# A change to a kernel

A Trainium2 kernel in Tile for eight cores. Each change is traced through the code before it is run; then its result is given, and at the end why.

## The inputs

From the reference program:

~~~python
kernel_name = 'mk_conv_seq_d1_conv_nchw256_4bc06a'
_drawn_inputs = setup_float32
def setup_float32(seed: int = 0):
    np.random.seed(seed)
    _w = jnp.asarray
    def _rec_inputs():
        import jax
        import jax.numpy as jnp
        _gk = jax.random.key(0)
        x = 7.22e-05 + 1 * jax.random.normal(jax.random.fold_in(_gk, 1), (32, 256, 32, 32), jnp.float32)
        return x
    x = _rec_inputs()
    def _L0_conv_setup():
        import jax, jax.numpy as jnp
        import numpy as np
        T_FRAME = 8
        BN_EPS = 1e-05
        def _conv1x1(x_flat, w, b):
            return jnp.einsum('oc,ncp->nop', w, x_flat) + b[None, :, None]
        key = jax.random.key(0)
        ks = jax.random.split(key, 9)
        N, C, H, W = (32, 256, 32, 32)
        scale = 1.0 / np.sqrt(C)
        return {'x': jax.random.normal(ks[0], (N, C, H, W), dtype=jnp.float32), 'w1': jax.random.normal(ks[1], (C, C), dtype=jnp.float32) * scale, 'b1': jax.random.normal(ks[2], (C,), dtype=jnp.float32) * 0.01, 'w2': jax.random.normal(ks[3], (C, C), dtype=jnp.float32) * scale, 'b2': jax.random.normal(ks[4], (C,), dtype=jnp.float32) * 0.01, 'w0': jax.random.normal(ks[5], (C, C), dtype=jnp.float32) * scale, 'b0': jax.random.normal(ks[6], (C,), dtype=jnp.float32) * 0.01, 'gamma': jax.random.normal(ks[7], (C,), dtype=jnp.float32) * 0.1 + 1.0, 'beta': jax.random.normal(ks[8], (C,), dtype=jnp.float32) * 0.01}
    _L0_conv_all = _L0_conv_setup()
    _L0_conv_in = {k: v for k, v in _L0_conv_all.items() if k in ('w1', 'b1', 'w2', 'b2', 'w0', 'b0', 'gamma', 'beta', )}
    del _L0_conv_all
    return {
        "x": x,
        "L0_conv_w1": _L0_conv_in["w1"],
        "L0_conv_b1": _L0_conv_in["b1"],
        "L0_conv_w2": _L0_conv_in["w2"],
        "L0_conv_b2": _L0_conv_in["b2"],
        "L0_conv_w0": _L0_conv_in["w0"],
        "L0_conv_b0": _L0_conv_in["b0"],
        "L0_conv_gamma": _L0_conv_in["gamma"],
        "L0_conv_beta": _L0_conv_in["beta"],
    }
def setup_float32(seed=0):
    import zlib
    import numpy as np
    out = dict(_drawn_inputs(seed))
    spreads = {}
    factors = {'L0_conv_b1': 8.0, 'L0_conv_b2': 8.0, 'L0_conv_b0': 8.0, 'L0_conv_beta': 8.0}
    for name, (base, spread) in spreads.items():
        noise = np.random.default_rng([zlib.crc32(name.encode()), seed]).standard_normal(out[name].shape)
        drawn = base * np.exp(spread * noise) if base else spread * noise
        out[name] = jnp.asarray(drawn.astype(out[name].dtype))
    for name, factor in factors.items():
        out[name] = (out[name] * factor).astype(out[name].dtype)
    return out
def setup_inputs():
    return {k: jnp.asarray(v).astype(jnp.bfloat16) for k, v in setup_float32(0).items()}
~~~

## The kernel

This version passes the check below.

~~~python
import contextlib
from concourse import bass, mybir
from concourse.libnrt import PhysicalAddress, logical_to_physical_core_id
from concourse.kernels.custom_comms.operand import get_peer_info
from concourse.masks import make_identity
BF = mybir.dt.bfloat16
F32 = mybir.dt.float32
F32R = mybir.dt.float32r
ET = mybir.EngineType
ACT = mybir.ActivationFunctionType
ALU = mybir.AluOpType
AX = mybir.AxisListType
P = 128
T = 8
NTOT = 32 * 1024
EPS = 1e-5
GROUP = [list(range(8))]
def input_shard_spec():
    return {"x": (("core_a", "core_b"), None, None, None)}
def route(arm, r):
    there = arm.logical - arm.logical % 8 + r
    p = PhysicalAddress.from_phys(
        logical_to_physical_core_id(there, arm.node_id_4, trn_type="TRN2"), node_id=arm.node_id_4)
    return get_peer_info(arm.pa, p)
def kernel(tc, ins, outs):
    nc = tc.nc
    with contextlib.ExitStack() as es:
        es.enter_context(tc.manual_schedule(engines={ET.PE, ET.Activation, ET.DVE, ET.SP}))
        body(tc, nc, ins, outs, es)
def body(tc, nc, ins, outs, es):
    out = outs[0]
    x = ins["x"]
    xv = x.rearrange("f (c p) y z -> f p c (y z)", p=P)
    keep = es.enter_context(tc.sbuf_pool(name="keep", bufs=1))
    ps = es.enter_context(tc.psum_pool(name="ps", bufs=1))
    pr = tc.sbuf_pool(name="pr", bufs=1, side="right")
    prE = pr.__enter__()
    pss = tc.psum_pool(name="pss", bufs=1, side="right")
    psS = pss.__enter__()
    psx = [tc.psum_pool(name="ps0", bufs=1)]
    psx.append(psx[0].__enter__())
    def S_tile(name):
        return psS.tile([P, 2, 512], F32, name=name, tag="S", bufs=2)
    def S3_tile(name):
        return psx[1].tile([P, 2, 512], F32, name=name, tag="S3", bufs=1)
    def u_tile(name, dt=F32, n=512):
        return ps.tile([P, n], dt, name=name, tag="u", bufs=2)
    turn, wide = [-1], [1]
    def c_tile(name, n=512):
        turn[0] += wide[0]
        if turn[0] % 4 < 2:
            return u_tile(name, n=n)
        return psx[1].tile([P, n], F32, name=name, tag="x", bufs=2)
    w1 = keep.tile([P, 2, 256], BF, name="w1")
    w2 = keep.tile([P, 2, 256], BF, name="w2")
    nc.sync.dma_start(out=w2[:], in_=ins["L0_conv_w2"].rearrange("(o p) c -> p o c", p=P))
    pid = nc.sync.partition_id()
    h = pid % 2
    w0 = keep.tile([P, 2, 256], BF, name="w0")
    xin = keep.tile([P, 2, T, 1024], BF, name="xin")
    vb = keep.tile([2, P], BF, name="vb")
    vecs = keep.tile([4, P], BF, name="vecs")
    def load_half(f, other, eng, h):
        start = 512 - h * 512 if other else h * 512
        eng.dma_start(out=xin[:, :, f, other * 512:(other + 1) * 512], in_=xv[f][:, :, bass.ds(start, 512)])
    def load_x(f):
        load_half(f, 0, nc.sync, h)
        load_half(f, 1, nc.sync, h)
    def row(nm):
        return ins[nm].rearrange("(o p) -> o p", p=P)
    nc.scalar.dma_start(out=w1[:], in_=ins["L0_conv_w1"].rearrange("(o p) c -> p o c", p=P))
    load_x(0)
    nc.sync.dma_start(out=w0[:], in_=ins["L0_conv_w0"].rearrange("(o p) c -> p o c", p=P))
    nc.scalar.dma_start(out=vb[:], in_=row("L0_conv_b1"))
    nc.gpsimd.dma_start(out=vecs[0:2, :], in_=row("L0_conv_gamma"))
    nc.gpsimd.dma_start(out=vecs[2:4, :], in_=row("L0_conv_beta"))
    w0T = keep.tile([P, 2, 256], BF, name="w0T")
    ident = keep.tile([P, P], BF, name="ident")
    make_identity(nc, ident[:])
    p1 = tc.sbuf_pool(name="p1", bufs=1)
    p1e = p1.__enter__()
    junk = p1e.tile([P, 512], BF, name="junk")
    nc.vector.memset(junk[:], 0.0)
    warm = S3_tile("warm")
    def warm_pe(n, cols=512):
        for _ in range(n):
            nc.tensor.matmul(warm[:, 0, 0:cols], lhsT=junk[:, 0:P], rhs=junk[:, 0:cols], start=True, stop=True)
    warm_pe(5)
    warm_pe(1, 256)
    z = keep.tile([P, 2, T, 512], BF, name="z")
    stat = keep.tile([P, 2, 2, T], F32, name="stat")
    nc.gpsimd.memset(stat[:], 0.0)
    pkt = [keep.tile([P, 4, 2], F32, name=f"pkt{hf}") for hf in range(2)]
    nmax = keep.tile([P, 28], F32, name="nmax")
    Lsum = keep.tile([P, 28], F32, name="Lsum")
    Rall = keep.tile([P, 28], F32, name="Rall")
    ones = keep.tile([P, 1], BF, name="ones")
    nc.gpsimd.memset(ones[:], 1.0)
    scr = keep.tile([P, 2], F32, name="scr")
    epst = keep.tile([P, 1], F32, name="epst")
    nc.gpsimd.memset(epst[:], EPS)
    load_x(1)
    load_x(2)
    for o in range(2):
        nc.sync.dma_start_transpose(out=w0T[:, :, o * P:(o + 1) * P], in_=w0[:, o, :])
    for f, o in ((3, 0), (3, 1), (4, 0), (5, 0), (6, 0), (7, 0), (4, 1), (5, 1), (6, 1), (7, 1)):
        load_half(f, o, nc.sync, h)
    m_sb = keep.tile([P, 2, 256], BF, name="m_sb")
    r_sb = keep.tile([P, 2], F32, name="r_sb")
    vcol = keep.tile([P, 4], F32, name="vcol")
    b1c = keep.tile([P, 2], BF, name="b1c")
    attn = [(0, 0)] + [(t - 1, t - 2) for t in range(2, T)]
    a_of = [0, 0] + list(range(1, 7))
    qs, ETs, VT = {}, {}, {}
    late = []
    def q_mm1(i, half, kh, bank, t=slice(0, 512)):
        nc.tensor.matmul(bank, lhsT=m_sb[:, kh, half * P:(half + 1) * P], rhs=xin[:, kh, attn[i][0], t],
                         start=kh == 0, stop=kh == 1)
    def q_mm(i, half, bank):
        for kh in range(2):
            q_mm1(i, half, kh, bank)
    def do_q0():
        q_tiles(0)
        ta, tb = slice(0, P), slice(P, 512)
        qa = [u_tile(f"q0a{half}", n=P)[:] for half in range(2)]
        qb = [S3_tile("q0b0")[:, 0, 0:384], S_tile("q0b1")[:, 0, 0:384]]
        q_mm1(0, 0, 0, qa[0], ta)
        q_mm1(0, 0, 0, qb[0], tb)
        q_mm1(0, 1, 0, qa[1], ta)
        q_mm1(0, 0, 1, qa[0], ta)
        q_mm1(0, 1, 1, qa[1], ta)
        q_mm1(0, 1, 0, qb[1], tb)
        q_mm1(0, 0, 1, qb[0], tb)
        q_mm1(0, 1, 1, qb[1], tb)
        for t, q in ((ta, qa), (tb, qb)):
            nc.vector.tensor_scalar(qs[0][:, 0, t], q[0], r_sb[:, 0:1], None, ALU.add)
            nc.scalar.activation(qs[0][:, 1, t], q[1], ACT.Identity, bias=r_sb[:, 1:2])
    def q_tiles(i):
        qs[i] = p1e.tile([P, 2, 512], BF, name=f"q{i}", tag="q", bufs=5)
        ETs[i] = (prE if i else keep).tile([P, 8, 512], BF, name=f"ET{i}")
    def q_half(i, half):
        if half == 0:
            q_tiles(i)
        bank = c_tile(f"qp{i}_{half}")
        q_mm(i, half, bank[:])
        if half:
            nc.scalar.activation(qs[i][:, half, :], bank[:], ACT.Identity, bias=r_sb[:, half:half + 1])
        else:
            nc.vector.tensor_scalar(qs[i][:, half, :], bank[:], r_sb[:, half:half + 1], None, ALU.add)
    def do_q(i, banks, on_act=False):
        q_tiles(i)
        for half in range(2):
            q_mm(i, half, banks[half])
        if on_act:
            nc.scalar.activation(qs[i][:, 0, :], banks[0], ACT.Identity, bias=r_sb[:, 0:1])
        else:
            nc.vector.tensor_scalar(qs[i][:, 0, :], banks[0], r_sb[:, 0:1], None, ALU.add)
        nc.scalar.activation(qs[i][:, 1, :], banks[1], ACT.Identity, bias=r_sb[:, 1:2])
    def flush():
        while late:
            late.pop(0)()
    def do_S(i, tb, tile=S_tile, between=None):
        f2 = attn[i][1]
        sp = tile(f"sp{i}_{tb}")
        k = i * 4 + tb
        for kh in range(2):
            for n in range(2):
                nc.tensor.matmul(sp[:, n, :], lhsT=qs[i][:, kh, tb * P:(tb + 1) * P],
                                 rhs=xin[:, kh, f2, n * 512:(n + 1) * 512], start=kh == 0, stop=kh == 1)
        nc.vector.tensor_reduce(nmax[:, k:k + 1], sp[:], AX.XY, ALU.max, negate=True)
        if between:
            between()
        flush()
        E = prE.tile([P, 1024], BF, name=f"E{i}_{tb}", tag="E", bufs=12)
        nc.scalar.activation(E[:], sp[:].rearrange("p n t -> p (n t)"), ACT.Exp, bias=nmax[:, k:k + 1],
                             accum_out=Lsum[:, k:k + 1])
        def norm():
            nc.vector.reciprocal(Rall[:, k:k + 1], Lsum[:, k:k + 1])
            if k < 26:
                nc.gpsimd.tensor_scalar(E[:], E[:], Rall[:, k:k + 1], 1.0, ALU.mult, ALU.mult)
            else:
                nc.vector.tensor_scalar(E[:], E[:], Rall[:, k:k + 1], None, ALU.mult)
            def transpose():
                nc.sync.dma_start_transpose(out=ETs[i][:, :, tb * P:(tb + 1) * P], in_=E[:])
            if held is None or k < 4:
                transpose()
            else:
                held.append(transpose)
        late.append(norm)
    held = []
    for f in range(T):
        VT[0, f] = (p1e if f < T - 1 else keep).tile([P, 8, P], BF, name=f"VT0_{f}", tag=f"VT0_{f}" if f < T - 1 else "VTl")
    def V_part(hf, f, kh, bank):
        if kh == 0 and hf:
            VT[1, f] = keep.tile([P, 8, P], BF, name=f"VT1_{f}", tag="VTl" if f == T - 1 else "VT1",
                                 bufs=1 if f == T - 1 else 3)
        for j in range(4):
            t = slice((kh * 4 + j) * P, (kh * 4 + j + 1) * P)
            for c in range(2):
                nc.tensor.matmul(bank[:, j * P:(j + 1) * P], lhsT=xin[:, c, f, t],
                                 rhs=w0T[:, c, hf * P:(hf + 1) * P], start=c == 0, stop=c == 1)
        def evac(act=kh == 1):
            dst = VT[hf, f][:, kh * 4:(kh + 1) * 4, :].rearrange("p j o -> p (j o)")
            if act:
                nc.scalar.copy(dst, bank)
            else:
                nc.vector.tensor_copy(dst, bank)
        return evac
    zps = {}
    def z_mm(hf, f, bank, js, t=slice(0, 512)):
        for j in js:
            nc.tensor.matmul(bank, lhsT=VT[hf, f][:, j, :], rhs=ETs[a_of[f]][:, j, t], start=j == 0, stop=j == 7)
    def z_stats(hf, f, bank, t=slice(0, 512), sums=None, later=False):
        s = [stat[:, hf, k, f:f + 1] for k in range(2)] if sums is None else sums
        n = t.stop - t.start
        sq = keep.tile([P, n], BF, name=f"sq{hf}_{f}_{n}", tag=f"sq{n}", bufs=1)
        nc.vector.tensor_scalar(z[:, hf, f, t], bank, 1.0, None, ALU.mult, ALU.add, accum_out=s[0])
        def square():
            return nc.scalar.activation(sq[:], bank, ACT.Square, scale=NTOT ** 0.5, accum_out=s[1])
        return square if later else square()
    rows = [slice(0, 256), slice(256, 384), slice(384, 512)]
    def z_last(hf):
        f, ones = order[hf][-1], []
        for th, t in enumerate(rows):
            bank = c_tile(f"zl{hf}_{th}", n=t.stop - t.start)[:]
            z_mm(hf, f, bank, range(8), t)
            k = [pkt[hf][:, 1 + th, i:i + 1] for i in range(2)]
            sq = keep.tile([P, t.stop - t.start], BF, name=f"sql{hf}_{th}", tag="sql", bufs=2)
            ones.append(nc.scalar.activation(sq[:], bank, ACT.Square, scale=NTOT ** 0.5, accum_out=k[1]))
            nc.vector.tensor_scalar(z[:, hf, f, t], bank, 1.0, None, ALU.mult, ALU.add, accum_out=k[0])
            if th == 0:
                nc.vector.tensor_reduce(pkt[hf][:, 0, 0:1], stat[:, hf, 0], AX.X, ALU.add)
                nc.vector.tensor_reduce(pkt[hf][:, 0, 1:2], stat[:, hf, 1], AX.X, ALU.add)
        return ones[1]
    order = [list(range(T)), [2, 3, 4, 5, 6, 7, 0, 1]]
    first = {}
    def prep_first(hf):
        first[hf] = zg, xb = [keep.tile([P, 3, 512], BF, name=f"{n}{hf}", tag=n, bufs=1) for n in ("zg", "xb")]
        f = order[hf][0]
        eng = nc.vector if hf else nc.gpsimd
        eng.tensor_scalar(zg[:], z[:, hf, f:f + 3, :], vcol[:, hf:hf + 1], 1.0, ALU.mult, ALU.mult)
        eng.tensor_scalar(xb[:], xin[:, hf, f:f + 3, 0:512], vcol[:, 2 + hf:3 + hf], 1.0, ALU.add, ALU.mult)
    vp = u_tile("vp", BF, 1024)
    nc.tensor.transpose(vp[:, 0:2], vb[:], ident[0:2, 0:2])
    nc.vector.tensor_copy(b1c[:], vp[:, 0:2])
    mp = [S_tile(f"mp{mh}") for mh in range(2)]
    for mh in range(2):
        for oh in range(2):
            nc.tensor.matmul(mp[mh][:, 0, 0:256], lhsT=w1[:, oh, mh * P:(mh + 1) * P], rhs=w2[:, oh, :],
                             start=oh == 0, stop=oh == 1)
    nc.vector.tensor_scalar(m_sb[:, 0, :], mp[0][:, 0, 0:256], 1.0 / 16, None, ALU.mult)
    nc.scalar.activation(m_sb[:, 1, :], mp[1][:, 0, 0:256], ACT.Identity, scale=1.0 / 16)
    rp = u_tile("rp")
    for mh in range(2):
        for oh in range(2):
            nc.tensor.matmul(rp[:, mh:mh + 1], lhsT=w2[:, oh, mh * P:(mh + 1) * P], rhs=b1c[:, oh:oh + 1],
                             start=oh == 0, stop=oh == 1)
    nc.vector.tensor_scalar(r_sb[:], rp[:, 0:2], 1.0 / 16, None, ALU.mult)
    do_q0()
    def prep_vecs():
        wp = c_tile("wp")[:].bitcast(BF)
        nc.tensor.transpose(wp[:, 0:4], vecs[:], ident[0:4, 0:4])
        nc.scalar.copy(vcol[:], wp[:, 0:4])
    def give_V(cc, sem, tiles):
        for arm in tc.SwitchCoreId([ET.Pool], n=256):
            i = route(arm, arm.logical % 8 ^ 1)
            for v in tiles:
                cc.remote_dma(v[:, 4:8, :], v[:, 0:4, :], remote_sem=sem, pid=i.peer_pid,
                              routing_id=i.peer_routing_id, dma_engine_mask=i.peer_dma_mask)
            cc.wait_inc(sem, bin(i.peer_dma_mask).count("1") * len(tiles), acquire=[v[:, 4:8, :] for v in tiles])
    def exchange():
        nonlocal held
        tiles = [VT[0, f] for f in range(T)]
        with tc.collective(replica_groups=GROUP, shared_outs=[v[:, 4:8, :] for v in tiles], sems=1, stream=2) as cc:
            give_V(cc, cc.sems[0], tiles)
        for transpose in held:
            transpose()
        held = None
    do_S(0, 0, S_tile)
    def q1():
        flush()
        do_q(1, [u_tile("q1a")[:], u_tile("q1b")[:]])
    do_S(0, 1, S_tile, between=q1)
    do_S(0, 2, S3_tile)
    do_S(0, 3, S_tile)
    do_q(2, [u_tile("q2a")[:], u_tile("q2b")[:]])
    do_S(1, 0, S_tile)
    do_S(1, 1, S3_tile)
    def swap_psx(n, four):
        psx[0].__exit__(None, None, None)
        psx[:] = [tc.psum_pool(name=f"ps{n}", bufs=1)]
        psx.append(psx[0].__enter__())
        turn[0], wide[0] = -1 if four else 0, four
    swap_psx(1, 1)
    def V0(f):
        V_part(0, f, 0, c_tile(f"v0_{f}")[:])(f % 2 == 1)
    def q(i):
        return [lambda: q_half(i, 0), lambda: q_half(i, 1)]
    def z0(f):
        def part(k):
            if k == 0:
                zps[f] = c_tile(f"z0_{f}")[:]
            z_mm(0, f, zps[f], range(2 * k, 2 * k + 2))
            if k == 3:
                z_stats(0, f, zps[f])
        return [lambda k=k: part(k) for k in range(4)]
    work = {6: [lambda: V0(0), lambda: V0(1)], 7: [lambda: V0(2), lambda: V0(3)],
            8: [lambda: V0(4), lambda: V0(5), lambda: V0(6)], 9: [lambda: V0(7)] + q(3), 10: q(4)}
    zs = [z0(f) for f in range(T - 1)]
    zq = q(5) + q(6) + zs[0] + zs[1] + zs[2] + zs[3] + zs[4] + zs[5] + zs[6]
    for u in range(11, 28):
        work[u] = [zq.pop(0) for _ in range(2 if u < 13 or u in (13, 16, 19) else 1)]
    work[12].append(prep_vecs)
    for u in range(6, 28):
        if u == 13:
            swap_psx(2, 0)
        tile = S3_tile if u >= 13 and u % 3 == 2 else S_tile
        first_S = u == 7
        if first_S:
            do_S(u // 4, u % 4, tile)
        for w in work[u]:
            w()
        if not first_S:
            do_S(u // 4, u % 4, tile)
        if u == 9:
            exchange()
    while len(zq) > 8:
        zq.pop(0)()
    flush()
    nc.scalar.activation(scr[:, 0:1], ones[:], ACT.Sqrt)
    swap_psx(3, 1)
    turn[0] = 1
    while zq:
        zq.pop(0)()
    prep_first(0)
    pss.__exit__(None, None, None)
    psy = es.enter_context(tc.psum_pool(name="psy", bufs=1, side="right"))
    def y_tile(name, n=512):
        return psy.tile([P, n], F32, name=name, tag="y", bufs=4)
    p1.__exit__(None, None, None)
    tail = es.enter_context(tc.sbuf_pool(name="tail", bufs=1))
    recv = [tail.tile([P, 8 - 1, T, 512], BF, name="recv0")]
    gath = [keep.tile([P, 32, 2], F32, name=f"gath{hf}") for hf in range(2)]
    def V1(f):
        return [V_part(1, f, kh, y_tile(f"v1_{f}_{kh}")[:]) for kh in range(2)]
    z_last(0)
    for k, f in enumerate(order[1][0:2]):
        V_part(1, f, 0, y_tile(f"v1_{f}_0")[:])(k == 1)
    def z1(f):
        bank = c_tile(f"z1_{f}")[:]
        z_mm(1, f, bank, range(8))
        return lambda later=False: z_stats(1, f, bank, later=later)
    sm = [keep.tile([P, 10], F32, name=f"sm{hf}") for hf in range(2)]
    def chain(hf):
        st, nvar, rstd, a, b, mg, nb = sm[hf][:, 0:2], *(sm[hf][:, 2 + i:3 + i] for i in range(6))
        g, be = vcol[:, hf:hf + 1], vcol[:, 2 + hf:3 + hf]
        zg, xb = first[hf]
        zo = [z[:, hf, f, :] for f in order[hf][0:3]]
        nc.vector.tensor_reduce(st, gath[hf][:].rearrange("p r k -> p k r"), AX.X, ALU.add)
        nc.vector.scalar_tensor_tensor(nvar, st[:, 0:1], st[:, 0:1], st[:, 1:2], ALU.mult, ALU.subtract)
        nc.vector.scalar_tensor_tensor(mg, st[:, 0:1], 1.0 / NTOT, g, ALU.mult, ALU.mult)
        nc.vector.tensor_scalar(nvar, nvar, 0.0, None, ALU.min)
        nc.scalar.activation(rstd, nvar, ACT.Sqrt, scale=-1.0 / (NTOT * NTOT), bias=epst[:])
        for k in range(2):
            nc.vector.tensor_scalar(zg[:, k, :], zg[:, k, :], mg, None, ALU.subtract)
        nc.vector.reciprocal(rstd, rstd)
        nc.scalar.activation(zg[:, 1, :], zg[:, 1, :], ACT.Identity, scale=rstd)
        nc.vector.scalar_tensor_tensor(nb, mg, -1.0, rstd, ALU.mult, ALU.mult)
        nc.vector.scalar_tensor_tensor(zo[0], zg[:, 0, :], rstd, xb[:, 0, :], ALU.mult, ALU.add)
        nc.scalar.activation(zg[:, 2, :], zg[:, 2, :], ACT.Identity, bias=nb, scale=rstd)
        nc.vector.tensor_tensor(a, g, rstd, ALU.mult)
        nc.vector.tensor_tensor(b, nb, be, ALU.add)
        nc.vector.tensor_tensor(zo[1], zg[:, 1, :], xb[:, 1, :], ALU.add)
        f = order[hf][3]
        nc.vector.tensor_scalar(z[:, hf, f, :], z[:, hf, f, :], a, b, ALU.mult, ALU.add)
        nc.vector.tensor_tensor(zo[2], zg[:, 2, :], xb[:, 2, :], ALU.add)
        add_x(hf, f)
        return a, b
    def add_x(hf, f):
        nc.vector.tensor_tensor(z[:, hf, f, :], z[:, hf, f, :], xin[:, hf, f, 0:512], ALU.add)
    def scale_z(hf, f, a, b):
        nc.scalar.activation(z[:, hf, f, :], z[:, hf, f, :], ACT.Identity, bias=b, scale=a)
    ov = out.rearrange("(v t) (h p) y x -> v h p t (y x)", v=4, h=2)
    n_sem = 17
    def broadcast(cc, sems, hf):
        inc = cc.remote_dma_broadcast_einops(gath[hf][:].rearrange("p (r a) k -> p r (a k)", a=4),
                                             pkt[hf][:].rearrange("p a k -> p (a k)"), remote_sem=sems[15],
                                             repeat="R p f -> S p R f")
        cc.wait_inc(sems[15], inc, acquire=[gath[hf][:]])
    pairs = [[slice(o[2 * k], o[2 * k] + 2) for k in range(4)] for o in order]
    def halves(p):
        return [slice(p.start, p.start + 1), slice(p.start + 1, p.stop)]
    def stores(cc, sems, hf, hold=None):
        parts = halves(pairs[hf][0]) + pairs[hf][1:]
        for arm in tc.SwitchCoreId([ET.Pool, ET.SP], n=256):
            r = arm.logical % 8
            if r == 0:
                cc.wait_entry_barrier(synchronizes=[])
                def send(dst, src):
                    return nc.sync.dma_start(out=dst, in_=src)
                def store(s, fs, hf=hf):
                    src = recv[hf][:, s - 1, fs] if s else z[:, hf, fs]
                    return send(ov[s // 2, hf][:, fs, (s % 2) * 512:(s % 2) * 512 + 512], src)
                def store2(s, fs):
                    if hf == 0 and fs is parts[-1]:
                        return
                    if fs.stop - fs.start > 1:
                        store(s, fs)
                        store(s + 1, fs)
                    else:
                        send(ov[s // 2, hf][:, fs.start].rearrange("p (r a) -> p r a", r=2),
                             recv[hf][:, s - 1:s + 1, fs.start])
                own = halves(pairs[hf][0]) + halves(pairs[hf][1])
                if hf:
                    last = pairs[0][-1]
                    for s, fs in [(2, p) for p in halves(last)] + [(s, last) for s in range(3, 8)]:
                        one = store(s, fs, 0)
                        if fs.start == last.start and s == 2:
                            tc.add_manual_dep(one.ins, hold.ins.name, mybir.DependencyInfo(
                                mybir.DependencyClass.Sync, mybir.DependencyReason.DATA), reason="behind the sums")
                        if s > 5:
                            store(0, own.pop(0))
                for fs in own:
                    store(0, fs)
                for k, fs in enumerate(parts):
                    cc.wait_inc(sems[k], 16 * 3, acquire=[recv[hf][:, 0:3, fs]])
                    store(1, fs)
                    store2(2, fs)
                    for s in (4, 6):
                        cc.wait_inc(sems[s // 2 * 5 - 5 + k], 8 * 2, acquire=[recv[hf][:, s - 1:s + 1, fs]])
                        store2(s, fs)
                    if k == 1:
                        store(0, parts[3])
                        store(0, parts[4])
            else:
                i = route(arm, 0)
                for k, fs in enumerate(parts):
                    cc.remote_dma(recv[hf][:, r - 1, fs], z[:, hf, fs], remote_sem=sems[max(r // 2 - 1, 0) * 5 + k],
                                  pid=i.peer_pid, routing_id=i.peer_routing_id, dma_engine_mask=i.peer_dma_mask)
    o1 = order[1]
    with tc.collective(replica_groups=GROUP, shared_outs=[gath[0][:], recv[0][:]] + [VT[1, f][:, 4:8, :] for f in o1[0:2]], sems=2 * n_sem) as cc:
        broadcast(cc, cc.sems[n_sem:], 0)
        give_V(cc, cc.sems[2 * n_sem - 1], [VT[1, f] for f in o1[0:2]])
        v2, s0 = V1(o1[2]), z1(o1[0])
        v2[0](True)
        a, b = chain(0)
        s1, v3 = z1(o1[1]), V1(o1[3])
        for f in range(4, T):
            scale_z(0, f, a, b)
        v2[1](False)
        add_x(0, 4)
        add_x(0, 5)
        s0 = s0(True)
        add_x(0, 6)
        v3[0](False)
        add_x(0, 7)
        s0()
        v3[1]()
        s1()
        stores(cc, cc.sems[n_sem:], 0)
    for k in range(2, T - 2):
        z1(o1[k])()
        for ev in V1(o1[k + 2]):
            ev()
    prep_first(1)
    pr.__exit__(None, None, None)
    tail1 = es.enter_context(tc.sbuf_pool(name="tail1", bufs=1, side="right"))
    recv.append(tail1.tile([P, 8 - 1, T, 512], BF, name="recv1"))
    with tc.collective(replica_groups=GROUP, shared_outs=[gath[1][:]] + [recv[1][:]], sems=n_sem, stream=1) as cc:
        z1(o1[T - 2])()
        hold = z_last(1)
        broadcast(cc, cc.sems, 1)
        a, b = chain(1)
        for f in o1[4:]:
            scale_z(1, f, a, b)
            add_x(1, f)
        stores(cc, cc.sems, 1, hold)
    psx[0].__exit__(None, None, None)
~~~

## The check

Each version is built for the chip and then run in the instruction-level simulator with its race detector on. The run must end, and the outputs must be finite and agree with the reference within bounds. A version can fail by a data race, a semaphore race, a deadlock, NaN or inf, wrong values, a read of memory that it has not written, or a refusal by the build. The simulator fills memory that was never written with NaN and refuses most reads of bytes that still belong to an earlier tile. Tile gives a tile its slot at its first write; tiles of one tag take their slots in the order in which the code first writes them, while other ready work may be reordered; a deadlock over slots is found when the kernel is built.

## Change 1, to the kernel above

~~~diff
--- before.py
+++ after.py
@@ -192,8 +192,10 @@
         VT[0, f] = (p1e if f < T - 1 else keep).tile([P, 8, P], BF, name=f"VT0_{f}", tag=f"VT0_{f}" if f < T - 1 else "VTl")
     def V_part(hf, f, kh, bank):
         if kh == 0 and hf:
-            VT[1, f] = keep.tile([P, 8, P], BF, name=f"VT1_{f}", tag="VTl" if f == T - 1 else "VT1",
-                                 bufs=1 if f == T - 1 else 3)
+            if f < 2:
+                VT[1, f] = keep.tile([P, 8, P], BF, name=f"VT1_{f}")
+            else:
+                VT[1, f] = prE.tile([P, 1024], BF, name=f"VT1_{f}", tag="E", bufs=12)[:].rearrange("p (j o) -> p j o", j=8)
         for j in range(4):
             t = slice((kh * 4 + j) * P, (kh * 4 + j + 1) * P)
             for c in range(2):
@@ -261,13 +263,17 @@
         wp = c_tile("wp")[:].bitcast(BF)
         nc.tensor.transpose(wp[:, 0:4], vecs[:], ident[0:4, 0:4])
         nc.scalar.copy(vcol[:], wp[:, 0:4])
-    def give_V(cc, sem, tiles):
+    def give_V(cc, sem, tiles, wait=True):
         for arm in tc.SwitchCoreId([ET.Pool], n=256):
             i = route(arm, arm.logical % 8 ^ 1)
             for v in tiles:
                 cc.remote_dma(v[:, 4:8, :], v[:, 0:4, :], remote_sem=sem, pid=i.peer_pid,
                               routing_id=i.peer_routing_id, dma_engine_mask=i.peer_dma_mask)
-            cc.wait_inc(sem, bin(i.peer_dma_mask).count("1") * len(tiles), acquire=[v[:, 4:8, :] for v in tiles])
+            if wait:
+                wait_V(cc, sem, tiles, arm)
+    def wait_V(cc, sem, tiles, arm):
+        i = route(arm, arm.logical % 8 ^ 1)
+        cc.wait_inc(sem, bin(i.peer_dma_mask).count("1") * len(tiles), acquire=[v[:, 4:8, :] for v in tiles])
     def exchange():
         nonlocal held
         tiles = [VT[0, f] for f in range(T)]
@@ -344,14 +350,15 @@
     def V1(f):
         return [V_part(1, f, kh, y_tile(f"v1_{f}_{kh}")[:]) for kh in range(2)]
     z_last(0)
-    for k, f in enumerate(order[1][0:2]):
-        V_part(1, f, 0, y_tile(f"v1_{f}_0")[:])(k == 1)
+    own_V = [V_part(1, f, 0, y_tile(f"v1_{f}_0")[:]) for f in order[1][0:4]]
+    own_V[0](False)
+    own_V[1](True)
     def z1(f):
         bank = c_tile(f"z1_{f}")[:]
         z_mm(1, f, bank, range(8))
         return lambda later=False: z_stats(1, f, bank, later=later)
     sm = [keep.tile([P, 10], F32, name=f"sm{hf}") for hf in range(2)]
-    def chain(hf):
+    def chain(hf, between=None):
         st, nvar, rstd, a, b, mg, nb = sm[hf][:, 0:2], *(sm[hf][:, 2 + i:3 + i] for i in range(6))
         g, be = vcol[:, hf:hf + 1], vcol[:, 2 + hf:3 + hf]
         zg, xb = first[hf]
@@ -361,6 +368,8 @@
         nc.vector.scalar_tensor_tensor(mg, st[:, 0:1], 1.0 / NTOT, g, ALU.mult, ALU.mult)
         nc.vector.tensor_scalar(nvar, nvar, 0.0, None, ALU.min)
         nc.scalar.activation(rstd, nvar, ACT.Sqrt, scale=-1.0 / (NTOT * NTOT), bias=epst[:])
+        if between:
+            between()
         for k in range(2):
             nc.vector.tensor_scalar(zg[:, k, :], zg[:, k, :], mg, None, ALU.subtract)
         nc.vector.reciprocal(rstd, rstd)
@@ -390,7 +399,7 @@
     pairs = [[slice(o[2 * k], o[2 * k] + 2) for k in range(4)] for o in order]
     def halves(p):
         return [slice(p.start, p.start + 1), slice(p.start + 1, p.stop)]
-    def stores(cc, sems, hf, hold=None):
+    def stores(cc, sems, hf, hold=None, then=None):
         parts = halves(pairs[hf][0]) + pairs[hf][1:]
         for arm in tc.SwitchCoreId([ET.Pool, ET.SP], n=256):
             r = arm.logical % 8
@@ -411,6 +420,8 @@
                         send(ov[s // 2, hf][:, fs.start].rearrange("p (r a) -> p r a", r=2),
                              recv[hf][:, s - 1:s + 1, fs.start])
                 own = halves(pairs[hf][0]) + halves(pairs[hf][1])
+                if then:
+                    then(arm)
                 if hf:
                     last = pairs[0][-1]
                     for s, fs in [(2, p) for p in halves(last)] + [(s, last) for s in range(3, 8)]:
@@ -437,31 +448,37 @@
                 for k, fs in enumerate(parts):
                     cc.remote_dma(recv[hf][:, r - 1, fs], z[:, hf, fs], remote_sem=sems[max(r // 2 - 1, 0) * 5 + k],
                                   pid=i.peer_pid, routing_id=i.peer_routing_id, dma_engine_mask=i.peer_dma_mask)
+                    if then and k == 1:
+                        then(arm)
     o1 = order[1]
-    with tc.collective(replica_groups=GROUP, shared_outs=[gath[0][:], recv[0][:]] + [VT[1, f][:, 4:8, :] for f in o1[0:2]], sems=2 * n_sem) as cc:
+    with tc.collective(replica_groups=GROUP, shared_outs=[gath[0][:], recv[0][:]] + [VT[1, f][:, 4:8, :] for f in o1[0:4]], sems=2 * n_sem) as cc:
         broadcast(cc, cc.sems[n_sem:], 0)
         give_V(cc, cc.sems[2 * n_sem - 1], [VT[1, f] for f in o1[0:2]])
-        v2, s0 = V1(o1[2]), z1(o1[0])
-        v2[0](True)
-        a, b = chain(0)
-        s1, v3 = z1(o1[1]), V1(o1[3])
+        own_V[2](True)
+        given = [VT[1, f] for f in o1[2:4]]
+        s0 = z1(o1[0])
+        def give_more():
+            own_V[3](True)
+            give_V(cc, cc.sems[2 * n_sem - 2], given, False)
+        a, b = chain(0, give_more)
+        s1, v4 = z1(o1[1]), V1(o1[4])
         for f in range(4, T):
             scale_z(0, f, a, b)
-        v2[1](False)
         add_x(0, 4)
         add_x(0, 5)
         s0 = s0(True)
         add_x(0, 6)
-        v3[0](False)
+        v4[0](False)
         add_x(0, 7)
         s0()
-        v3[1]()
+        v4[1]()
         s1()
-        stores(cc, cc.sems[n_sem:], 0)
+        stores(cc, cc.sems[n_sem:], 0, then=lambda arm: wait_V(cc, cc.sems[2 * n_sem - 2], given, arm))
     for k in range(2, T - 2):
         z1(o1[k])()
-        for ev in V1(o1[k + 2]):
-            ev()
+        if k + 3 < T:
+            for ev in V1(o1[k + 3]):
+                ev()
     prep_first(1)
     pr.__exit__(None, None, None)
     tail1 = es.enter_context(tc.sbuf_pool(name="tail1", bufs=1, side="right"))
~~~

### Trace

1. Hunks in diff order.
 - `V_part`: VT[1,0] and VT[1,1] become untagged `keep` tiles. VT[1,2..7] become `prE` tiles of tag "E" (bufs=12), viewed as [P,8,128].
 - `give_V` gains `wait`; its wait moves into the new `wait_V`.
 - `own_V` holds four own halves (f = 2,3,4,5) in y banks; two are evacuated at once.
 - `chain` gains `between`, called after the Sqrt.
 - `stores` gains `then`: called first on r == 0, and after k == 1 on the other cores.
 - First hf=1 collective block: four VT tiles in `shared_outs`, a second `give_V` on `cc.sems[2 * n_sem - 2]`, `V1(o1[4])` inside, `sems=2 * n_sem` unchanged.
 - Trailing loop: V1 runs three ahead instead of two.

2. Tag E slots. Are the slots of VT[1,f] free? The E tiles number 28 (k = 0..27), so VT1_2 is number 28 and takes slot 28 % 12 = 4, last held by E16. VT1_7 is number 33, slot 9, last held by E21. Every E is last read by its transpose, issued before the final z0 matmuls that need ET6. VT1_4 is first written through `shared_outs` or `own_V[2]`, VT1_5 likewise, both after VT1_2 and VT1_3. The old readers never wait for anything in this part, so no slot cycle forms.

3. Shapes. The E-tag tile is [P,1024] BF, 2048 bytes, the same as E. `rearrange("p (j o) -> p j o", j=8)` gives o = 128. `VT[hf, f][:, j, :]` is then [128,128], and the evacuation's `[:, kh*4:(kh+1)*4, :]` merges back to 512 contiguous elements. All match the y bank of 512 fp32.

4. Does anything read a `prE` tile after `pr.__exit__`? `order[1]` is [2,3,4,5,6,7,0,1]. The loop runs k = 2..5, so z1 covers f = 4,5,6,7 before the exit. Afterwards only `z1(o1[6])` (f=0) and `z_last(1)` (f=1) run, using VT[1,0] and VT[1,1] in `keep`, and ET0 (`a_of[0]` = `a_of[1]` = 0), which `q_tiles` also puts in `keep`. That is what `if f < 2:` secures.

5. Space in `keep`: three VT1 slots (6144 bytes per partition) go and two untagged tiles (4096) come; VTl stays for VT0_7. The total shrinks. Untagged tiles made by name, such as `pkt{hf}`, already live side by side.

6. Coverage of V1. Own halves plus gifts: f = 2,3,4,5. Inside the collective: `V1(o1[4])`, f = 6. Loop: k=2 gives o1[5] = 7, k=3 gives 0, k=4 gives 1, k=5 gives k+3 = 8, skipped. Every f has a producer before its z1: f=7 is made at k=2 and read at k=5; f=6 is read at k=4.

7. PSUM y banks, bufs=4. `own_V` fills slots 0..3. Slots 0 and 1 are evacuated before the collective, slot 2 after its opening, slot 3 in `give_more`. `V1(o1[4])` then takes slots 0 and 1, and `V1(7)` takes 2 and 3. `V1(o1[4])` is emitted after `chain`, so all evacuations precede it in code. No stall closes on itself here.

8. The postponed wait. `z1(o1[2])` (f=4) reads `VT[1,4][:, 4:8, :]`, which the peer writes. `wait_V` acquires those bytes in `stores`, ahead of the loop in code. On r == 0 it precedes the stores; on the rest it follows k == 1. Each core sends its gifts in `give_more`, earlier than `stores`, so no core waits before it has given. The order is present, provided the semaphore itself is sound.

9. Semaphore indices. With n_sem = 17, the collective has `cc.sems[0..33]`. `broadcast(cc, cc.sems[n_sem:], 0)` uses `sems[15]` of that slice: absolute index 17 + 15 = 32. `stores` uses slice entries `max(r // 2 - 1, 0) * 5 + k`, 0..14: absolute 17..31. The first `give_V` uses `2 * n_sem - 1` = 33. The second uses `2 * n_sem - 2` = 32. Is index 32 a spare? It is not: it is the broadcast's semaphore. The lower 0..16 are not touched in this block.

10. Can the two uses meet? Core A waits in `broadcast` with `cc.wait_inc(sems[15], inc, acquire=[gath[hf][:]])` for packets from the group. Its pair core B sends its gifts of f=4,5 in `give_more`, with `remote_sem` 32 on A. What holds B's gift back? In B, `own_V[3](True)` is an ACT copy issued after the Sqrt, which needs B's `gath`; B's Pool has also passed B's own broadcast wait. So B holds all packets addressed to B before it sends f=5.

11. Does that order B's gift after A's wait? B's full `gath` says that every core sent its packet, and that B's copies landed. It says nothing about the copies addressed to A: those are separate writes with separate increments. Take core C's packet to A as still in flight while its packet to B has landed. B passes, B's gift lands and adds to A's semaphore 32, and A's count can reach `inc` with C's packet missing. The Trainium skill's DMA page gives the same arithmetic: two DMAs in flight sharing one semaphore can let a wait pass on the other's completions, and nothing orders DMAs across engines. The entry barrier lies before both transfers, so it does not separate them.

12. Could a printed line separate them? A's own gift to B has no effect on A's semaphore. B waits for nothing from A after A's broadcast wait before giving: `give_V(..., given, False)` has no wait. The earlier gift on 33 is acquired by B, but A issues it after A's `broadcast` wait in Pool program order. Does that close the gap? B's Pool executes `wait_inc` on 33 inside the first `give_V` before it reaches the second one, and that count comes from A's gift of f=2,3, emitted after A's `cc.wait_inc` on 32.

13. Step 12 therefore gives a possible chain: A's wait on 32, A's gift on 33, B's wait on 33, B's gift on 32. It holds if `wait_inc` blocks the Pool queue, so that A's send stands behind A's broadcast wait. The printed lines place `wait_inc` and the sends of `give_V` in one program order, and the `SwitchCoreId([ET.Pool])` arms put those of `give_V` on Pool. `broadcast` has no switch, so the engine carrying its wait is not shown. If the wait is carried by the readers of `gath` (DVE) instead, the chain is broken.

14. The second wait on 32 counts anew with `wait_inc`. If the count is cumulative within the collective, it follows `inc` on the same semaphore; whether that needs a reset is not shown. `manual_schedule` covers PE, Activation, DVE and SP, not Pool, and the first `give_V`'s sends read VT[1,2] and VT[1,3], not `gath`, so no data edge keeps them behind the broadcast wait.

15. Weighing. Slots, shapes, banks, pool lifetime and producers close. The open fault is index 32 shared by the broadcast of sums and the second gift, kept apart at best by the Pool-order chain of step 13, which no data dependency enforces. The expected first failure is a wait that different increments can meet. The remaining chance of passing is that the chain on Pool does order them.

Verdict before the run: it fails with a semaphore race (chance of passing: 30 in 100).

### Result

The version failed with a semaphore race.

~~~text
concourse.bass_interp.WorkerRaceCondition: Worker process crashed during simulation: 1 (exit code 1), 5 (exit code 1), 8 (exit code 1)
Worker 1 raised bass_rust.SemaphoreRace: DVE (I-26112) waits for semaphore $134 collective_33_88 >= 16, which can be met by core 7 (I-3177) (incremented it to 2), core 1 (I-3177) (incremented it to 4), core 2 (I-3177) (incremented it to 6), core 5 (I-3177) (incremented it to 8), core 1 (I-3975) (incremented it to 24) and also by core 1 (I-3975) (incremented it to 24), core 6 (I-3177) (incremented it to 26), core 0 (I-3177) (incremented it to 28): on hardware the wait may pass after either.
(The other workers' errors are in this exception's `raised`, and on stderr.)
~~~

## Trying a fix

Steps 9 to 11 found it: $134 is index 32, where DVE's `gath` wait for 16 counts 2 per core from I-3177. Core 1's gift, likely I-3975, lifts it from 8 to 24. `cc.sems[n_sem - 1]` is idle here, and its counterpart in the last collective too.

~~~diff
--- before.py
+++ after.py
@@ -460,5 +460,5 @@
         def give_more():
             own_V[3](True)
-            give_V(cc, cc.sems[2 * n_sem - 2], given, False)
+            give_V(cc, cc.sems[n_sem - 1], given, False)
         a, b = chain(0, give_more)
         s1, v4 = z1(o1[1]), V1(o1[4])
@@ -474,5 +474,5 @@
         v4[1]()
         s1()
-        stores(cc, cc.sems[n_sem:], 0, then=lambda arm: wait_V(cc, cc.sems[2 * n_sem - 2], given, arm))
+        stores(cc, cc.sems[n_sem:], 0, then=lambda arm: wait_V(cc, cc.sems[n_sem - 1], given, arm))
     for k in range(2, T - 2):
         z1(o1[k])()
~~~

The second gift and its wait move together to index 16, while the sums keep 32, the first gift 33 and the stores 17 to 31. No semaphore or byte is added. The last collective uses only its entries 0 to 15, so even a reuse of the lower half meets no traffic on 16. The remaining risk is a hidden fault in the postponed wait inside the arms or in the E slots. Chance of passing: 77 in 100.

The patched version passed the check.

The run confirms that moving the second gift and its wait to `cc.sems[n_sem - 1]` passes the check; the patched version was not run on a chip. This cures the fault: the sums' count has index 32 to itself again. No order or semaphore is added, and the early gift and postponed wait stay. Both hunks were run together. That index 16 would meet no traffic even under reuse by the last collective is reasoned from its entries 0 to 15, not tested.

## Why change 1 failed

An increment that a wait did not count is safe when it is ordered after the wait, or after the increments that the wait counted. The second gift was neither: it follows at most the sender's own sums, which say nothing of the packets still on their way to the receiver. This is the settled behaviour of a wait for at least a count. Before the change index 32 carried only the broadcast of sums, so nothing else could fill its count. On a chip this is harm, not only a checker's objection: `chain` could sum `gath` with packets missing and give wrong statistics. No chip run shows it (not run).

The trace in hindsight. The forecast was right. Steps 9 and 11 decided it: index 32 is the broadcast's, and a gift can fill its count.

Step 10 is false in "B's Pool has also passed B's own broadcast wait": as called in this kernel, `wait_inc` executes nothing on Pool, and the message shows DVE waiting. Step 12 is false in "A issues it after A's `broadcast` wait in Pool program order" and in "B's Pool executes `wait_inc` on 33", for the same reason, so the chain of step 13 does not exist. Step 13 made its chain conditional on blocking and named DVE as the case that breaks it; the result settles that doubt. Step 14 said that the second wait "counts anew" and left the reset open; the message shows one running count for both transfers, so that wait does not count from zero. Step 11's place for the entry barrier rested on no printed line of this order.

The trace named no second fault, and the patched version's run showed none.

To carry over. When a transfer is added to a collective, expand every semaphore index, slices included, to its absolute slot, and check that a slot shared with another transfer, where the first wait does not count both, has something ordering the second increment after the first wait or after the increments which that wait counts.
